# A change to a kernel

A Trainium2 kernel in raw Bass. Each change is traced through the code before it is run; then its result is given, and at the end why.

## The inputs

From the reference program:

~~~python
kernel_name = 'mk_adj_preln_d1_adj_r2_9495a3'
_drawn_inputs = setup_inputs
def setup_inputs(seed: int=0):
    np.random.seed(seed)
    _w = jnp.asarray
    def _rec_inputs():
        import jax
        import jax.numpy as jnp
        _gk = jax.random.key(seed)
        x = 7.22e-05 + 1 * jax.random.normal(jax.random.fold_in(_gk, 1), (8, 1024, 512), jnp.float32)
        _w = (1.0 + jnp.arange(1024, dtype=jnp.float32)) ** (-0.5)
        _w = _w / _w.mean()
        _pij = jnp.clip(0.00195312 * _w[:, None] * _w[None, :], 0.0, 1.0)
        _a = jax.random.uniform(jax.random.fold_in(_gk, 2), (8, 1024, 1024)) < _pij
        _a = jnp.logical_or(_a, jnp.eye(1024, dtype=bool))
        adj = _a.astype(jnp.int32)
        return (x, adj)
    x, adj = _rec_inputs()
    def _L0_gnn_setup():
        import jax, jax.numpy as jnp
        import numpy as np
        import math
        D_MODEL = 512
        N_HEADS = 16
        D_HEAD = D_MODEL // N_HEADS
        B, S = (4, 1024)
        key = jax.random.key(seed)
        ks = jax.random.split(key, 10)
        x = jax.random.normal(ks[0], (B, S, D_MODEL), dtype=jnp.float32)
        mask = jax.random.randint(ks[1], (B, S, S), 0, 2, dtype=jnp.int32)
        eye = jnp.eye(S, dtype=jnp.int32)[None]
        mask = jnp.maximum(mask, eye)
        std = 1.0 / math.sqrt(D_MODEL)
        Wq = jax.random.normal(ks[2], (D_MODEL, D_MODEL), dtype=jnp.float32) * std
        Wk = jax.random.normal(ks[3], (D_MODEL, D_MODEL), dtype=jnp.float32) * std
        Wv = jax.random.normal(ks[4], (D_MODEL, D_MODEL), dtype=jnp.float32) * std
        Wo = jax.random.normal(ks[5], (D_MODEL, D_MODEL), dtype=jnp.float32) * std
        bq = jnp.zeros((D_MODEL,), dtype=jnp.float32)
        bk = jnp.zeros((D_MODEL,), dtype=jnp.float32)
        bv = jnp.zeros((D_MODEL,), dtype=jnp.float32)
        bo = jnp.zeros((D_MODEL,), dtype=jnp.float32)
        return {'x': x, 'mask': mask, 'Wq': Wq, 'bq': bq, 'Wk': Wk, 'bk': bk, 'Wv': Wv, 'bv': bv, 'Wo': Wo, 'bo': bo}
    _L0_gnn_all = _L0_gnn_setup()
    _L0_gnn_in = {k: v for k, v in _L0_gnn_all.items() if k in ('Wq', 'bq', 'Wk', 'bk', 'Wv', 'bv', 'Wo', 'bo')}
    del _L0_gnn_all
    return {'x': x, 'adj': adj, 'L0_gnn_Wq': _L0_gnn_in['Wq'], 'L0_gnn_bq': _L0_gnn_in['bq'], 'L0_gnn_Wk': _L0_gnn_in['Wk'], 'L0_gnn_bk': _L0_gnn_in['bk'], 'L0_gnn_Wv': _L0_gnn_in['Wv'], 'L0_gnn_bv': _L0_gnn_in['bv'], 'L0_gnn_Wo': _L0_gnn_in['Wo'], 'L0_gnn_bo': _L0_gnn_in['bo']}
def setup_inputs(seed=0):
    import zlib
    import numpy as np
    out = dict(_drawn_inputs(seed))
    spreads = {'L0_gnn_bq': (0.0, 0.692),
     'L0_gnn_bk': (0.0, 0.8),
     'L0_gnn_bv': (0.0, 0.1),
     'L0_gnn_bo': (0.0, 0.1)}
    factors = {}
    for name, (base, spread) in spreads.items():
        noise = np.random.default_rng([zlib.crc32(name.encode()), seed]).standard_normal(out[name].shape)
        drawn = base * np.exp(spread * noise) if base else spread * noise
        out[name] = jnp.asarray(drawn.astype(out[name].dtype))
    for name, factor in factors.items():
        out[name] = (out[name] * factor).astype(out[name].dtype)
    return out
~~~

## The kernel

This version passes the check below. Parts that the changes do not touch are left out, as marked.

~~~python
import concourse.bass as bass
from concourse import mybir
from contextlib import ExitStack
B, S, D, H, P = 8, 1024, 512, 16, 128
DH = D // H
DC = D // P
QT = S // P
HG = P // DH
SCALE = float(DH) ** -0.5
EPS = 1e-5
MASKED = -1e30
F32 = mybir.dt.float32
# ... lines 13 to 16 left out
def general_attention(nc, flag, x, adj, Wq, bq, Wk, bk, Wv, bv, Wo, bo, ident, out, scratch):
    qT_s, kT_s, v_s, o_s = scratch
    ctx = ExitStack()
    with ctx:
        def sb(name, shape, dt=F32):
            return ctx.enter_context(nc.sbuf_tensor("g_" + name, shape, dt))
        def sem(name):
            return ctx.enter_context(nc.semaphore("g_" + name))
        w = [sb(n, [P, DC, D]) for n in ("wq", "wk", "wv", "wo")]
        bqk = [sb(n, [P, DC]) for n in ("bq", "bk")]
        bv_row, bo_row = sb("bv_row", [P, D]), sb("bo_row", [P, D])
        idt = sb("ident", [P, P])
# ... lines 29 to 37 left out
        bias = sb("bias", [P, QT, S])
# ... lines 39 to 48 left out
        ps = ctx.enter_context(nc.psum_tensor("g_ps", [P, 8, 512], F32))
# ... lines 50 to 57 left out
        gap = sb("gap", [P, 1])
# ... lines 59 to 70 left out
        x_t = x.rearrange("b (t p) d -> (b t) p d", p=P)
# ... lines 72 to 81 left out
        def _(sp):
# ... lines 83 to 117 left out
        def _(dve):
# ... lines 119 to 168 left out
        def _(act):
# ... lines 170 to 185 left out
        def _(pe):
# ... lines 187 to 229 left out
HALF = 512
UNITS = D // P
SWEEPS = S // HALF
PAIRS = HG // 2
TILES = SWEEPS * QT * PAIRS
SWEEP = QT * PAIRS
UP = 64.0
STACKED = 16 * 2 * P // DH
RING_KT = 4
# ... lines 239 to 244 left out
BIG = 1e30
PROJ = [("q", 0), ("q", 1), ("k", 0), ("k", 1), ("v", 0), ("v", 1)]
NORMS = ("n", 0)
PIECES = {"q": 12, "k": 12, "y": 12, "v": 48, "t": 4, "n": 16}
# ... lines 249 to 251 left out
SUMMED = {1: 0, 2: 2, 3: 4, 5: 6, 6: 8}
SUMS = 10
# ... lines 254 to 279 left out
STATS_AT = {(1, 15): 0, (1, 18): 1, (1, 21): 2, (1, 23): 3, (1, 26): 4, (1, 27): 5, (1, 28): 6, (1, 30): 7}
MEANS_AT, RSTD_AT, SHIFT_AT = (1, 31), (2, 1), (2, 5)
# ... lines 282 to 287 stand in the diff
def spread_out(chunk, slots):
    n = PIECES[chunk[2]]
    cuts = [n * i // len(slots) for i in range(len(slots) + 1)]
    return {at: (*chunk, a, z) for at, a, z in zip(slots, cuts, cuts[1:]) if a < z}
def chunk_plan():
    plan = {}
    for b in range(B):
        for up in range(UNITS):
# ... lines 296 to 302 left out
PLAN = chunk_plan()
SEQUENCE = [c[:4] for at in sorted(PLAN) for c in PLAN[at] if c[5] == PIECES[c[2]]]
ENDS = {c[:4]: at for at in PLAN for c in PLAN[at] if c[5] == PIECES[c[2]]}
def after_products(lag):
    table = {}
    for c in SEQUENCE:
        if c[2:] in lag[c[1]]:
# ... lines 310 to 319 stand in the diff
    return count(kinds, PRO_CHUNKS) + sum(c[2] in kinds for c in SEQUENCE[:SEQUENCE.index(chunk)])
def two_before(chunk):
    i = SEQUENCE.index(chunk)
    return SEQUENCE[i - 2] if i >= 2 else None
def fast_attention(nc, x, adjT, Wq, bq, Wk, bk, Wv, bv, Wo, bo, ident, headones, out, parts, flag):
    ctx = ExitStack()
    with ctx:
        def sb(name, shape, dt=F32):
            return ctx.enter_context(nc.sbuf_tensor(name, shape, dt))
        def sem(name):
            return ctx.enter_context(nc.semaphore(name))
# ... lines 331 to 333 left out
        b_in = sb("b_in", [P, 3, DC])
        b_up = sb("b_up", [P, 3, DC])
        bo_row = sb("bo_row", [P, D])
        idt = sb("idt", [P, P])
        head1 = sb("head1", [P, HG], BF16)
# ... lines 339 to 341 left out
        gap = sb("gap", [P, 1])
# ... lines 343 to 351 left out
        part = {c: sb(f"{c}_part", [P, 2, S], F16) for c in "qk"}
        squares = sb("squares", [P, 2, S], BF16)
        norms = sb("norms", [P, 2 * QT * HG])
        stack = {c: sb(f"{c}_stack", [P, 2, HG, S], F16) for c in "qk"}
        v_sb = sb("v_sb", [P, 2, QT, P])
        ring = sb("ring", [P, RING_KT * PAIRS, 2 * HALF])
        acc = sb("acc", [P, 2, PAIRS, 2 * HALF])
        o_raw = sb("o_raw", [P, S])
# ... lines 360 to 379 stand in the diff
        stored = [sem(f"stored_{k}") for k in range(X_SLOTS)]
        x_t = x.rearrange("b (t p) d -> b t p d", p=P)
# ... lines 382 to 386 left out
        def slot_of(kt, pair):
            return kt % RING_KT * PAIRS + pair
# ... lines 389 to 395 stand in the diff
            return acc[:, t // 4, t // 2 % 2, t % 2 * D:(t % 2 + 1) * D]
        def unit_no(b, up):
            return b * UNITS + up
# ... lines 399 to 406 left out
        def _(sp):
            def load_x(b, t):
                sp.dma_start(x_in[:, t % X_SLOTS, :], x_rows[bass.ds((b + 1) * QT + (t - QT), 1)].rearrange("a p d -> p (a d)"))\
                    .then_inc(x_loaded[t % X_SLOTS], 16)
# ... lines 411 to 417 stand in the diff
                                     parts[kind][:, hl, :].rearrange("(h p) n -> p h n", h=HG)).then_inc(s["stack_loaded"], 16)
            def load_edges(g, i):
# ... lines 420 to 455 stand in the diff
                    for j in range(TILES):
                        G = U * TILES + j
                        for g, _, kind, t in [c for c in LOW_AT.get(G - 1, ()) if c[2] == "y"]:
# ... lines 459 to 461 left out
                        for c in [c for c in HIGH_AT.get(G - 1, ()) if c[2] in "qk"]:
                            if c[3] == 1:
                                sp.wait_ge(s["high_ready"], chunk_no(SPLIT, c) + 1)
                                store_part(c[2], 0)
                        for c in [c for c in LOW_AT.get(G - 1, ()) if c[2] in "qk"]:
                            if c[3] == 1:
                                sp.wait_ge(s["low_ready"], chunk_no(SPLIT, c) + 1)
# ... lines 469 to 472 left out
                        for g, _, kind, t in [c for c in LOW_AT.get(G - 3, ()) if c[2] == "y"]:
# ... lines 474 to 476 left out
                            elif not last:
                                load_x(g + 1, t + X_SLOTS - QT)
                        for g, u, kind, t in [c for c in LOW_AT.get(G - 3, ()) if c[2] in "qk"]:
# ... lines 480 to 486 stand in the diff
                        if last:
                            continue
                        if up == 1 and first and j < X_SLOTS:
# ... lines 490 to 494 left out
                        for c in [c for c in SEQUENCE if c[2] == "t" and ENDS[c] == G - 1]:
                            g, _, _, t = c
                            sp.wait_ge(s["chunk_ready"], chunk_no(ALL, c) + 1)
                            load_x(*((g + 1, t + X_SLOTS) if t + X_SLOTS < QT else (g, t + X_SLOTS - QT)))
                        if up == UNITS - 1:
                            if j in (6, 8):
                                sp.wait_ge(s["mask_ready"], (b + 1) * 2 * QT - 2 + j // 8)
                                load_edges(b + 1, j // 8)
                            for i, m in enumerate(MASK_AT[UNITS - 1]):
                                if m == j - 1:
                                    sp.wait_ge(s["mask_ready"], (b + 1) * 2 * QT + i + 1)
                                    load_edges(b + 1, i + EDGE_SLOTS)
            graph(0, True, False)
# ... lines 508 to 510 left out
            for half in range(2):
                sp.wait_ge(s["den_done"], len(TERMS) * B * UNITS * SWEEPS)
                sp.dma_start(acc[:, half].rearrange("p a (c d) -> p (a c) d", d=D),
                             x_t[B - 1, QT // 2 * half:QT // 2 * (half + 1)].rearrange("t p d -> p t d")).then_inc(x_last_loaded[half], 16)
# ... lines 515 to 520 left out
        def _(pe):
            def bank_free(chunk):
# ... lines 523 to 525 left out
                elif kind == "v":
                    pe.wait_ge(s["v_ready"], chunk_no("v", chunk) + 1)
                elif kind == "y":
                    pe.wait_ge(s["y_ready"], chunk_no("y", chunk) + 1)
                else:
                    pe.wait_ge(s["norms_ready"], chunk_no("n", chunk) + 1)
            def chunk(b, up, kind, t, piece, to):
                U = unit_no(b, up)
                this = (b, up, kind, t)
                if piece == 0:
                    if kind == "q" and up == UNITS - 1:
                        pe.wait_ge(s["low_ready"], chunk_no(SPLIT, next(c for c in SEQUENCE if c[2] == "t" and c[0] == b and c[3] == t * QT // 2 + QT // 2 - 1)) + 1)
                    if kind == "t":
                        pe.wait_ge(s["x_normed"], (b + 1) * QT + t + 1)
                    if kind == "y":
                        pe.wait_ge(s["o_ready"], UNITS * b)
                    if kind == "n":
                        pe.wait_ge(s["squared"], 4 * (U + 2))
# ... lines 544 to 549 stand in the diff
            def products(kind, t, hg, piece, to, bank, tile):
                cols = slice(hg * P, (hg + 1) * P)
                for m in range(piece, to):
                    if kind == "t":
                        i = nc.tensor.transpose(bank[:, m * P:(m + 1) * P], tile[:, m * P:(m + 1) * P], idt[:])
                    elif kind in "qk":
                        k, c = divmod(m, DC)
                        w, h = ((w_hi, hT_hi), (w_hi, hT_lo), (w_lo, hT_hi))[k]
                        i = nc.tensor.matmul(bank, w[WQ if kind == "q" else WK][:, c, cols], h[:, c, t * HALF:(t + 1) * HALF],
                                             start=m == 0, stop=m == 3 * DC - 1)
                    elif kind == "v":
                        tt, km = divmod(m, 3 * DC)
                        k, c = divmod(km, DC)
                        w, h = ((w_hi, hT_hi), (w_lo, hT_hi), (w_hi, hT_lo))[k]
                        tok = slice((t * QT // 2 + tt) * P, (t * QT // 2 + tt + 1) * P)
                        i = nc.tensor.matmul(bank[:, tt * P:(tt + 1) * P], h[:, c, tok], w[WV][:, c, cols], start=km == 0, stop=km == 3 * DC - 1)
                    elif kind == "n":
                        jj, tt = divmod(m, QT)
                        i = nc.tensor.matmul(bank[:, m * HG:(m + 1) * HG], squares[:, jj, tt * P:(tt + 1) * P], head1[:], start=True, stop=True)
                    else:
                        k, c = divmod(m, DC)
                        w, o = ((w_hi, oT_hi), (w_lo, oT_hi), (w_hi, oT_lo))[k]
                        i = nc.tensor.matmul(bank, o[:, c, t * P:(t + 1) * P], w[WO][:, c, :], start=m == 0, stop=m == 3 * DC - 1)
                return i
            def scores(U, up, j):
# ... lines 575 to 582 stand in the diff
                    h = 2 * pair + hh
                    i = nc.tensor.matmul(ps_s(j)[:, hh, :], stack["k"][:, up % 2, h, kt * P:(kt + 1) * P],
                                         stack["q"][:, up % 2, h, half * HALF:(half + 1) * HALF], start=True, stop=True)
                i.then_inc(s["score_ready"], 1)
            def weighted(U, up, half, kt, very_first):
                V = U * SWEEPS + half
                if kt == 0:
                    if half == 0:
                        pe.wait_ge(s["v_ready"], 2 * (U + 1))
                    if not very_first:
                        pe.wait_ge(s["o_scaled"], V)
                pe.wait_ge(s["prob_ready"], V * SWEEP + PAIRS * (kt + 1))
# ... lines 595 to 614 left out
            def graph(b, first, last):
                for up in range(UNITS):
                    U = unit_no(b, up)
                    for j in range(TILES):
# ... lines 619 to 621 left out
                        elif not (last and up == UNITS - 1):
                            scores(U + 1, up + 1, 0)
                        if half == 0 and not (first and up == 0):
                            blocks(U - 1, up + 1, 1, r + SWEEP, False)
# ... lines 626 to 651 stand in the diff
            graph(B - 1, False, True)
            U = B * UNITS - 1
            for r in range(SWEEP, 2 * SWEEP):
                blocks(U, UNITS - 1, 1, r, False)
            pe.wait_ge(s["o_ready"], UNITS * B)
            for t in range(QT):
                products("y", t, 0, 0, PIECES["y"], ps[:, t, :], None).then_inc(s["chunk_ready"], 1)
        @block.scalar
        def _(act):
            def exp(U, j):
# ... lines 662 to 664 left out
                nc.scalar.activation(tile, tile, ACT.Exp, scale=SCALE / UP / UP).then_inc(s["prob_ready"], 1)
            def high(bank, kind, t, up, hg, stored_before, spare):
                half = slice(t * HALF, (t + 1) * HALF)
                if kind == "t":
                    nc.scalar.activation(hT_hi[:, :, t * P:(t + 1) * P], bank.rearrange("p (c n) -> p c n", n=P), ACT.Relu)\
# ... lines 670 to 676 stand in the diff
                    if spare is not None:
                        act.wait_ge(s["pv_done"], spare)
                    nc.scalar.activation(v_sb[:, (up + 1) % 2, t * QT // 2:(t + 1) * QT // 2, :], bank.rearrange("p (c n) -> p c n", n=P), ACT.Copy)\
                        .then_inc(s["v_ready"], 1)
            def square(ns, kind, t, normed):
                half = slice(t * HALF, (t + 1) * HALF)
                act.wait_ge(s["high_ready"], ns + 1)
                if normed is not None:
                    act.wait_ge(s["norms_ready"], normed)
                nc.scalar.activation(squares[:, "qk".index(kind), half], part[kind][:, 0, half], ACT.Square, scale=1 / UP).then_inc(s["squared"], 1)
# ... lines 687 to 696 left out
            def rstds(g):
                act.wait_ge(s["x_mean"], g + 1)
                nc.scalar.activation(rstd[:], mv[:, :, 1], ACT.Ln, bias=eps[:]).then_inc(s["ln_var"], 1)
                act.wait_ge(s["ln_var"], g + 1)
                nc.scalar.activation(rstd[:], rstd[:], ACT.Exp, scale=-0.5).then_inc(s["rstd_ready"], 1)
            def normalise(b, first, t):
# ... lines 703 to 706 left out
                nc.scalar.activation(tile, tile, ACT.Identity, bias=shift[:, t:t + 1], scale=rstd[:, t:t + 1]).then_inc(s["x_normed"], 1)
            def to_mask(g, i):
                half, kt = divmod(i, QT)
                act.wait_ge(edges_loaded[i % EDGE_SLOTS], 16 * (g * (2 * QT // EDGE_SLOTS) + i // EDGE_SLOTS + 1))
                nc.scalar.activation(mask[:, kt, half * HALF:(half + 1) * HALF], edges[:, i % EDGE_SLOTS, :].bitcast(U32), ACT.Relu,
                                     bias=big[:], scale=-BIG).then_inc(s["mask_ready"], 1)
            def graph(b, first, last):
                for up in range(UNITS):
# ... lines 715 to 720 stand in the diff
                            reciprocal(U * SWEEPS)
                        if j == O_HIGH_AT[up] and not (first and up == 0):
                            y_read = chunk_no(ALL, (b, 1, "y", QT - 1)) + 1 if up == 1 and not first else None
                            o_high(U - 1, (up - 1) % UNITS, y_read)
                        for c in HIGH_AT.get(U * TILES + j, ()):
# ... lines 726 to 737 stand in the diff
                            continue
                        if (up, j) == RSTD_AT:
                            rstds(b + 1)
                        if (up, j) in NORMALISE_AT:
                            normalise(b, first, NORMALISE_AT[up, j])
                        if up == UNITS - 1:
                            for i, m in enumerate(MASK_AT[UNITS - 1]):
                                if m == j:
# ... lines 746 to 765 stand in the diff
            graph(B - 1, False, True)
            U = B * UNITS - 1
            reciprocal(U * SWEEPS + 1)
            o_high(U, UNITS - 1, None)
        @block.vector
        def _(dve):
            def masked(U, j, very_first):
                half, r = divmod(j, SWEEP)
                kt, pair = divmod(r, PAIRS)
                V = U * SWEEPS + half
                before = (V - 1, kt + QT - RING_KT) if kt < RING_KT else (V, kt - RING_KT)
                if not (kt < RING_KT and very_first):
                    W, k = before
# ... lines 779 to 781 left out
                    else:
                        dve.wait_ge(s["sum_done"], SUMS * W + SUMMED[k if k in SUMMED else k + 1] + pair + 1)
# ... lines 784 to 787 left out
            def low(bank, ns, kind, t, hg, stored_before=None):
                half = slice(t * HALF, (t + 1) * HALF)
                dve.wait_ge(s["high_ready"], ns + 1)
                if kind == "t":
                    nc.vector.scalar_tensor_tensor(out=hT_lo[:, :, t * P:(t + 1) * P], in0=bank.rearrange("p (c n) -> p c n", n=P), scalar=0.0,
                                                   in1=hT_hi[:, :, t * P:(t + 1) * P], op0=ALU.max, op1=ALU.subtract).then_inc(s["low_ready"], 1)
# ... lines 794 to 800 stand in the diff
                dve.wait_ge(s["chunk_ready"], n + 1)
                nc.vector.tensor_tensor(norms[:], bank[:, 0:2 * QT * HG], norms[:], ALU.max).then_inc(s["norms_ready"], 1)
            def output(bank, n, g, t):
                dve.wait_ge(s["chunk_ready"], n + 1)
                dve.wait_ge(s["x_biased"], g * QT + t + 1)
                tile = x_in[:, t % X_SLOTS, :]
# ... lines 807 to 813 stand in the diff
                nc.vector.bn_stats(stats[:, t, :], tile).then_inc(s["x_stats"], 1)
            def means(g):
# ... lines 816 to 824 left out
            def scale_o(U, half):
                V = U * SWEEPS + half
# ... lines 827 to 829 left out
                nc.vector.tensor_tensor(o_raw[:, half * HALF:(half + 1) * HALF], ps[:, BANK_O, :], rden[:], ALU.mult).then_inc(s["o_scaled"], 1)
# ... lines 831 to 834 left out
            def graph(b, first, last):
                for up in range(UNITS):
                    U = unit_no(b, up)
                    for j in range(TILES):
# ... lines 839 to 844 stand in the diff
                            scale_o(U, 0)
                        if j == O_LOW_AT[up] and not (first and up == 0):
                            o_low(U - 1, (up - 1) % UNITS)
# ... lines 848 to 861 left out
                        for c in LOW_AT.get(U * TILES + j, ()):
                            g, u, kind, t = c
                            if kind == "n":
                                largest_norms(chunk_bank(c), chunk_no(ALL, c))
# ... lines 866 to 872 stand in the diff
            nc.vector.memset(norms[:], 0.0).then_inc(s["const_ready"], 1)
            def weights_low(n):
                dve.wait_ge(s["w_hi_ready"], n + 1)
                nc.vector.scalar_tensor_tensor(out=w_lo[n][:], in0=staging(n), scalar=UP, in1=w_hi[n][:], op0=ALU.mult, op1=ALU.subtract)\
                    .then_inc(s["w_lo_ready"], 1)
            def normalise_first(t):
                if t == 0:
                    dve.wait_ge(s["rstd_ready"], 1)
                nc.vector.tensor_scalar(x_first(t), x_first(t), mv[:, t, 0:1], rstd[:, t:t + 1], ALU.subtract, ALU.mult).then_inc(s["x_normed"], 1)
# ... lines 882 to 908 stand in the diff
            graph(B - 1, False, True)
            U = B * UNITS - 1
# ... lines 911 to 913 left out
            for t in range(QT):
                dve.wait_ge(s["chunk_ready"], base + t + 1)
                dve.wait_ge(s["x_biased"], (B - 1) * QT + t + 1)
                nc.vector.scalar_tensor_tensor(out=x_last(t), in0=ps[:, t, :], scalar=1 / UP / UP, in1=x_last(t),
                                               op0=ALU.mult, op1=ALU.add).then_inc(s["y_ready"], 1)
# ... lines 919 to 930 left out
        def _(pool):
            def sums(U, j, very_first):
                half, r = divmod(j, SWEEP)
                kt, pair = divmod(r, PAIRS)
                V = U * SWEEPS + half
                group, n = kt // 4, SUMS * V + SUMMED[kt] + pair
                pool.wait_ge(s["prob_ready"], U * TILES + j + 1)
# ... lines 938 to 943 stand in the diff
                nc.gpsimd.tensor_tensor(acc[:, group, pair, :], first_of, ring[:, slot_of(kt, pair), :], ALU.add).then_inc(s["sum_done"], 1)
            def bias_x(b, first, g, t):
                if b is None:
# ... lines 947 to 950 left out
                nc.gpsimd.tensor_tensor(tile, tile, bo_row[:], ALU.add).then_inc(s["x_biased"], 1)
            def graph(b, first, last):
                for up in range(UNITS):
                    U = unit_no(b, up)
                    for j in range(TILES):
                        if not first:
                            if (up, j) in BIAS_AT:
# ... lines 958 to 964 stand in the diff
            graph(B - 1, False, True)
            for t in range(QT):
# ... lines 967 to 969 left out
def program(nc, x, adj, adjT, Wq, bq, Wk, bk, Wv, bv, bv_cols, Wo, bo, ident, headones, out):
    scratch = [nc.dram_tensor(n, shape, F32, kind="Internal").ap()
               for n, shape in (("qT_s", [B, D, S]), ("kT_s", [B, D, S]), ("v_s", [B, S, D]), ("o_s", [B, S, D]))]
    parts = {c: nc.dram_tensor(c + "_parts", [P, 2, S], F16, kind="Internal").ap() for c in "qk"}
# ... lines 974 to 994 left out
~~~

## The check

Each version is built for the chip and then run in the instruction-level simulator with its race detector on. The run must end, and the outputs must be finite and agree with the reference within bounds. A version can fail by a data race, a semaphore race, a deadlock, NaN or inf, wrong values, a read of memory that it has not written, or a refusal by the build. The simulator fills memory that was never written with NaN and refuses most reads of bytes that still belong to an earlier tile.

## Change 1, to the kernel above

~~~diff
--- before.py
+++ after.py
@@ -282,6 +282,7 @@
 NORMALISE_AT = {(2, 5): 0, (2, 7): 1, (2, 9): 2, (2, 11): 3, (2, 19): 4, (2, 28): 5, (2, 30): 6, (3, 6): 7}
 BIAS_AT = {(0, 5): 0, (0, 7): 1, (0, 10): 2, (0, 11): 3, (0, 22): 4, (0, 26): 5, (0, 29): 6, (1, 0): 7}
 MASK_AT = {3: [17, 18, 20, 22, 23, 25, 27, 29], 0: [1, 4, 5, 7, 11, 12, 14, 15]}
+MASK_FIRST = [13, 15, 17, 19, 21, 23, 25, 27]
 RECIPROCAL_AT, SCALE_O_AT = 2, 5
 O_HIGH_AT, O_LOW_AT = [5, 15, 6, 5], [7, 19, 13, 7]
 EDGE_SLOTS = 2
@@ -310,10 +311,13 @@
             table.setdefault(ENDS[c] + lag[c[1]][c[2:]], []).append(c)
     return table
 HIGH_AT, SQUARE_AT, LOW_AT = (after_products(lag) for lag in (HIGH_AFTER, SQUARE_AFTER, LOW_AFTER))
-PRO_CHUNKS = [("t", n) for n in range(QT)] + PROJ + [NORMS]
-WEIGHTS_AFTER = {("t", 3): 2, ("t", 7): 3}
+PRO_CHUNKS = [("t", n) for n in range(QT)] + [("q", 0), ("k", 0), ("q", 1), ("k", 1), ("v", 0), NORMS, ("v", 1)]
+EARLY_BANK_OF = [4, 5, 6, 7, 0, 1, 2, 3, 4, 5, 6, 7, 4, 6, 5]
+BANK_LEFT_BY = {("q", 0): ("t", 0), ("k", 0): ("t", 1), ("q", 1): ("t", 2), ("k", 1): ("t", 3), ("v", 0): ("q", 0), NORMS: ("q", 1), ("v", 1): ("k", 0)}
 ALL = "qkvtyn"
 SPLIT = "qkt"
+EARLY_LOWS = [("t", 0), ("t", 1), ("t", 2), ("t", 3), ("q", 0), ("k", 0), ("t", 4), ("t", 5), ("t", 6), ("t", 7), ("q", 1), ("k", 1)]
+LOWS_BEFORE = {c: n + 1 for n, c in enumerate(EARLY_LOWS)}
 def count(kinds, chunks):
     return sum(c[0] in kinds for c in chunks)
 def chunk_no(kinds, chunk):
@@ -360,20 +364,19 @@
         rden = sb("rden", [P, HALF])
         ps = ctx.enter_context(nc.psum_tensor("ps", [P, 8, HALF], F32))
         BANK_O, BANK_D, BANK_M = 4, 5, 6
-        EARLY_BANK, EARLY_BANKS = 4, 4
         def ps_s(j):
             return ps[:, 2 * (j % 2):2 * (j % 2) + 2, :]
         def chunk_bank(chunk):
             return ps[:, BANK_M + SEQUENCE.index(chunk) % 2, :]
         def early_bank(m):
-            return ps[:, EARLY_BANK + m % EARLY_BANKS, :]
-        names = ("w_loaded_0 w_loaded_1 x_first_0 x_first_1 x_last_0 x_last_1 q_high_stored k_high_stored q_low_stored k_low_stored w_hi_ready w_lo_ready const_ready const_loaded "
+            return ps[:, EARLY_BANK_OF[m], :]
+        names = ("w_loaded_0 w_loaded_1 w_loaded_2 w_loaded_3 x_first_0 x_first_1 x_first_2 x_first_3 x_last_0 x_last_1 q_high_stored k_high_stored q_low_stored k_low_stored w_hi_ready w_lo_ready const_ready ident_loaded biases_loaded const_loaded q_first_stored k_first_stored first_half_stacked second_half_stacked "
                  "stack_loaded chunk_ready high_ready low_ready v_ready norms_ready squared score_ready score_masked prob_ready "
                  "pv_done sum_done den_done ln_done rden_ready o_scaled o_hi_ready o_ready mask_ready x_stats x_mean ln_var rstd_ready shift_ready "
                  "x_normed x_biased y_ready limits_ready limits_everywhere verdict_step")
         s = {n: sem(n) for n in names.split()}
-        w_loaded = [s["w_loaded_0"], s["w_loaded_1"]]
-        x_first_loaded = [s["x_first_0"], s["x_first_1"]]
+        w_loaded = [s[f"w_loaded_{n}"] for n in range(4)]
+        x_first_loaded = [s[f"x_first_{n}"] for n in range(4)]
         x_last_loaded = [s["x_last_0"], s["x_last_1"]]
         x_loaded = [sem(f"x_loaded_{k}") for k in range(X_SLOTS)]
         edges_loaded = [sem(f"edges_loaded_{k}") for k in range(EDGE_SLOTS)]
@@ -389,7 +392,8 @@
         def head_of(tile, h):
             return tile[:, h % 2 * HALF:(h % 2 + 1) * HALF]
         def staging(n):
-            return ring[:, 4 * (n % 2):4 * (n % 2) + 2, :].rearrange("p a (c n) -> p (a c) n", n=D)
+            tile = ring[:, 4 * n:4 * n + 2, :] if n < 2 else acc[:, n - 2, :, :]
+            return tile.rearrange("p a (c n) -> p (a c) n", n=D)
         def x_first(t):
             return ring[:, (2, 3, 6, 7)[t // 2], t % 2 * D:(t % 2 + 1) * D]
         def x_last(t):
@@ -411,7 +415,7 @@
             def store_part(kind, hl):
                 sp.dma_start(parts[kind][:, hl, :], part[kind][:, hl, :]).then_inc(s[f"{kind}_{('high', 'low')[hl]}_stored"], 16)
             def load_stack(U, parity, kind, hl):
-                sp.wait_ge(s[f"{kind}_{('high', 'low')[hl]}_stored"], 16 * (U + 1))
+                sp.wait_ge(s[f"{kind}_{('high', 'low')[hl]}_stored"], 16 * U)
                 for quarter, which in enumerate({"q": (0, 1, 0, 1), "k": (0, 0, 1, 1)}[kind]):
                     if which == hl:
                         sp.dma_start(stack[kind][quarter * DH:(quarter + 1) * DH, parity, :, :],
@@ -420,36 +424,39 @@
                 half, kt = divmod(i, QT)
                 sp.dma_start(edges[:, i % EDGE_SLOTS, :], adj_t[at(g), kt, :, half * HALF:(half + 1) * HALF].rearrange("a p q -> p (a q)"))\
                     .then_inc(edges_loaded[i % EDGE_SLOTS], 16)
+            def store_first(kind, half):
+                tokens = slice(half * HALF, (half + 1) * HALF)
+                sp.dma_start(parts[kind][:, :, tokens], part[kind][:, :, tokens]).then_inc(s[kind + "_first_stored"], 16)
+            def load_first(kind, half):
+                tokens = slice(half * HALF, (half + 1) * HALF)
+                sp.wait_ge(s[kind + "_first_stored"], 16 * (half + 1))
+                for quarter, hl in enumerate({"q": (0, 1, 0, 1), "k": (0, 0, 1, 1)}[kind]):
+                    sp.dma_start(stack[kind][quarter * DH:(quarter + 1) * DH, 0, :, tokens],
+                                 parts[kind][:, hl, tokens].rearrange("(h p) n -> p h n", h=HG))\
+                        .then_inc(s[("first_half_stacked", "second_half_stacked")[half]], 16)
             def load_weights(n):
-                if n >= 2:
-                    sp.wait_ge(s["w_lo_ready"], n - 1)
-                sp.dma_start(staging(n), (Wq, Wk, Wv, Wo)[n].rearrange("(c p) n -> p c n", p=P)).then_inc(w_loaded[n % 2], 16)
-            for half in range(2):
-                sp.dma_start(ring[:, 2 + 4 * half:4 + 4 * half, :].rearrange("p a (c d) -> p (a c) d", d=D),
-                             x_t[0, QT // 2 * half:QT // 2 * (half + 1)].rearrange("t p d -> p t d")).then_inc(x_first_loaded[half], 16)
+                sp.dma_start(staging(n), (Wq, Wk, Wv, Wo)[n].rearrange("(c p) n -> p c n", p=P)).then_inc(w_loaded[n], 16)
+            for n in range(4):
+                sp.dma_start(ring[:, (2, 3, 6, 7)[n], :].rearrange("p (c d) -> p c d", d=D), x_t[0, 2 * n:2 * n + 2].rearrange("t p d -> p t d"))\
+                    .then_inc(x_first_loaded[n], 16)
             load_weights(0)
             load_weights(1)
-            for m, bias in enumerate((bq, bk, bv)):
-                sp.dma_start(b_in[:, m, :], bias).then_inc(s["const_loaded"], 16)
-            sp.dma_start(bo_row[:], bo.partition_broadcast(P)).then_inc(s["const_loaded"], 16)
-            sp.dma_start(idt[:], ident).then_inc(s["const_loaded"], 16)
-            sp.dma_start(head1[:], headones).then_inc(s["const_loaded"], 16)
             load_edges(0, 0)
+            load_weights(2)
             load_edges(0, 1)
-            load_weights(2)
             load_weights(3)
-            for i in range(2, QT):
-                sp.wait_ge(s["mask_ready"], i - 1)
-                load_edges(0, i)
-            for n, kind in enumerate("qk"):
-                sp.wait_ge(s["low_ready"], QT + 2 * n + 2)
-                for hl in range(2):
-                    store_part(kind, hl)
-                for hl in range(2):
-                    load_stack(0, 0, kind, hl)
-            for i in range(QT, QT + 2):
-                sp.wait_ge(s["mask_ready"], i - 1)
-                load_edges(0, i)
+            for n, (half, kind) in enumerate(((0, "q"), (0, "k"), (1, "q"), (1, "k"))):
+                sp.wait_ge(s["low_ready"], {0: QT // 2 + 1, 1: QT // 2 + 2, 2: QT + 3, 3: QT + 4}[n])
+                store_first(kind, half)
+                if n == 1:
+                    load_first("q", 0)
+                    load_first("k", 0)
+                if n == 3:
+                    load_first("q", 1)
+                if n >= 2:
+                    sp.wait_ge(s["mask_ready"], n - 1)
+                    load_edges(0, n)
+            load_first("k", 1)
             def graph(b, first, last):
                 for up in range(UNITS):
                     U = unit_no(b, up)
@@ -480,7 +487,11 @@
                             if t == 1:
                                 load_stack(unit_no(g, u) + 1, (u + 1) % 2, kind, 1)
                         if up == 0:
-                            for i, m in enumerate(MASK_AT[0]):
+                            kt = j // PAIRS + 1
+                            if first and j % PAIRS == 0 and 2 <= kt < QT:
+                                sp.wait_ge(s["mask_ready"], kt + 1)
+                                load_edges(0, kt + EDGE_SLOTS)
+                            for i, m in enumerate(MASK_FIRST if first else MASK_AT[0]):
                                 if m == j - 1 and QT + i + EDGE_SLOTS < 2 * QT:
                                     sp.wait_ge(s["mask_ready"], b * 2 * QT + QT + i + 1)
                                     load_edges(b, QT + i + EDGE_SLOTS)
@@ -544,6 +555,10 @@
                     before = two_before(this)
                     if before:
                         bank_free(before)
+                    elif SEQUENCE.index(this) == 0:
+                        pe.wait_ge(s["norms_ready"], 1)
+                    else:
+                        pe.wait_ge(s["low_ready"], QT + 4)
                 i = products(kind, t, (up + 1) % UNITS, piece, to, chunk_bank(this), x_in[:, t % X_SLOTS, :])
                 if to == PIECES[kind]:
                     i.then_inc(s["chunk_ready"], 1)
@@ -575,8 +590,13 @@
                 half, r = divmod(j, SWEEP)
                 kt, pair = divmod(r, PAIRS)
                 T = U * TILES + j
-                if j == 0:
-                    pe.wait_ge(s["stack_loaded"], STACKED * (U + 1))
+                if U == 0:
+                    if j == 0:
+                        pe.wait_ge(s["first_half_stacked"], 16 * 8)
+                    if j == QT:
+                        pe.wait_ge(s["second_half_stacked"], 16 * 8)
+                elif j == 0:
+                    pe.wait_ge(s["stack_loaded"], STACKED * U)
                 if not (isinstance(T, int) and T < 2):
                     pe.wait_ge(s["score_masked"], T - 1)
                 for hh in range(2):
@@ -626,26 +646,39 @@
                         if half == 1:
                             blocks(U, up, 0, r + SWEEP, first and up == 0)
                         blocks(U, up, half, r, first and up == 0 and half == 0)
+                        if first and up == 0 and j == 0:
+                            early("v", 1)
+                        if first and up == 0 and j == 1:
+                            pe.wait_ge(s["w_lo_ready"], 4)
                         for run in PLAN.get(U * TILES + j, ()):
                             chunk(*run)
-            pe.wait_ge(s["const_loaded"], 16 * 6)
-            for m, (kind, t) in enumerate(PRO_CHUNKS):
-                if (kind, t) in PROJ[::2]:
-                    pe.wait_ge(s["w_lo_ready"], "qkv".index(kind) + 1)
+            def early(kind, t):
+                m = PRO_CHUNKS.index((kind, t))
+                bank = early_bank(m)
                 if kind == "t":
                     pe.wait_ge(s["x_normed"], t + 1)
-                if kind == "q" and t == 0:
-                    pe.wait_ge(s["low_ready"], QT)
+                else:
+                    pe.wait_ge(s["low_ready"], LOWS_BEFORE[BANK_LEFT_BY[kind, t]])
                 if kind == "n":
                     pe.wait_ge(s["squared"], 4)
-                if m >= EARLY_BANKS:
-                    pe.wait_ge(s["low_ready"], m - EARLY_BANKS + 1)
-                products(kind, t, 0, 0, PIECES[kind], early_bank(m), x_first(t)).then_inc(s["chunk_ready"], 1)
-            pe.wait_ge(s["w_lo_ready"], 4)
-            pe.wait_ge(s["low_ready"], QT + 4)
-            pe.wait_ge(s["v_ready"], 2)
-            pe.wait_ge(s["norms_ready"], 1)
+                if kind in "qk":
+                    pe.wait_ge(s["high_ready"], QT // 2 * (t + 1) + (2 if t else 0))
+                    products(kind, t, 0, 0, DC, bank, None)
+                    pe.wait_ge(s["low_ready"], LOWS_BEFORE["t", QT // 2 * (t + 1) - 1])
+                    products(kind, t, 0, DC, 2 * DC, bank, None)
+                    pe.wait_ge(s["w_lo_ready"], "qk".index(kind) + 1)
+                    products(kind, t, 0, 2 * DC, 3 * DC, bank, None).then_inc(s["chunk_ready"], 1)
+                else:
+                    if kind == "v":
+                        pe.wait_ge(s["w_lo_ready"], 3)
+                    products(kind, t, 0, 0, PIECES[kind], bank, x_first(t) if kind == "t" else None).then_inc(s["chunk_ready"], 1)
+            pe.wait_ge(s["ident_loaded"], 16)
+            for kind, t in PRO_CHUNKS[:QT + 4]:
+                early(kind, t)
             scores(0, 0, 0)
+            early("v", 0)
+            pe.wait_ge(s["const_loaded"], 16 * 2)
+            early("n", 0)
             graph(0, True, False)
             for b in range(1, B - 1):
                 graph(b, False, False)
@@ -670,7 +703,7 @@
                         .then_inc(s["high_ready"], 1)
                 elif kind in "qk":
                     if stored_before is not None:
-                        act.wait_ge(s[kind + "_high_stored"], stored_before)
+                        act.wait_ge(s[kind + ("_high_stored" if stored_before else "_first_stored")], stored_before or 2 * 16)
                     m = "qk".index(kind)
                     nc.scalar.activation(part[kind][:, 0, half], bank, ACT.Identity, bias=b_up[:, m, hg:hg + 1]).then_inc(s["high_ready"], 1)
                 else:
@@ -715,6 +748,8 @@
                     U = unit_no(b, up)
                     for j in range(TILES):
                         exp(U, j)
+                        if first and up == 0 and j == 0:
+                            early_high("v", 1)
                         if j == RECIPROCAL_AT and not (first and up == 0):
                             reciprocal(U * SWEEPS - 1)
                         if j == SWEEP + RECIPROCAL_AT:
@@ -726,12 +761,12 @@
                             g, u, kind, t = c
                             W = unit_no(g, u)
                             act.wait_ge(s["chunk_ready"], chunk_no(ALL, c) + 1)
-                            high(chunk_bank(c), kind, t, u, (u + 1) % UNITS, 16 * (W + 1), 8 * SWEEPS * W if W else None)
+                            high(chunk_bank(c), kind, t, u, (u + 1) % UNITS, 16 * W, 8 * SWEEPS * W if W else None)
                         for c in SQUARE_AT.get(U * TILES + j, ()):
                             g, u, kind, t = c
                             square(chunk_no(SPLIT, c), kind, t, chunk_no("n", (g, u, *NORMS)))
                         if up == 0:
-                            for i, m in enumerate(MASK_AT[0]):
+                            for i, m in enumerate(MASK_FIRST if first else MASK_AT[0]):
                                 if m == j:
                                     to_mask(b, QT + i)
                         if last:
@@ -746,20 +781,37 @@
                                     to_mask(b + 1, i)
             nc.scalar.preload_act_table_set("natural_log_exp_and_others")
             def weights_high(n):
-                act.wait_ge(w_loaded[n % 2], 16 * (n // 2 + 1))
+                act.wait_ge(w_loaded[n], 16)
                 nc.scalar.activation(w_hi[n][:], staging(n), ACT.Copy, scale=UP).then_inc(s["w_hi_ready"], 1)
+            def early_high(kind, t):
+                m = PRO_CHUNKS.index((kind, t))
+                act.wait_ge(s["chunk_ready"], m + 1)
+                high(early_bank(m), kind, t, -1, 0, None, None)
+            act.dma_start(idt[:], ident).then_inc(s["ident_loaded"], 16)
+            for m, bias in enumerate((bq, bk, bv)):
+                act.dma_start(b_in[:, m, :], bias).then_inc(s["biases_loaded"], 16)
+            act.dma_start(head1[:], headones).then_inc(s["const_loaded"], 16)
+            act.dma_start(bo_row[:], bo.partition_broadcast(P)).then_inc(s["const_loaded"], 16)
+            act.wait_ge(s["const_ready"], 4)
+            rstds(0)
             weights_high(0)
+            for t in range(QT // 2):
+                early_high("t", t)
             weights_high(1)
-            act.wait_ge(s["const_ready"], 6)
-            rstds(0)
-            for m, (kind, t) in enumerate(PRO_CHUNKS):
-                if kind in "qkvt":
-                    act.wait_ge(s["chunk_ready"], m + 1)
-                    high(early_bank(m), kind, t, -1, 0, None, None)
-                if (kind, t) in WEIGHTS_AFTER:
-                    weights_high(WEIGHTS_AFTER[kind, t])
-                if kind in "qk":
-                    square(m, kind, t, None)
+            for t in range(QT // 2, QT):
+                early_high("t", t)
+            act.wait_ge(s["const_ready"], 5)
+            early_high("q", 0)
+            weights_high(2)
+            early_high("k", 0)
+            square(QT, "q", 0, None)
+            square(QT + 1, "k", 0, None)
+            early_high("q", 1)
+            square(QT + 2, "q", 1, None)
+            early_high("k", 1)
+            square(QT + 3, "k", 1, None)
+            weights_high(3)
+            early_high("v", 0)
             graph(0, True, False)
             for b in range(1, B - 1):
                 graph(b, False, False)
@@ -794,7 +846,7 @@
                 else:
                     m = "qk".index(kind)
                     if stored_before is not None:
-                        dve.wait_ge(s[kind + "_low_stored"], stored_before)
+                        dve.wait_ge(s[kind + ("_low_stored" if stored_before else "_first_stored")], stored_before or 2 * 16)
                     nc.vector.scalar_tensor_tensor(out=part[kind][:, 1, half], in0=bank, scalar=b_up[:, m, hg:hg + 1],
                                                    in1=part[kind][:, 0, half], op0=ALU.add, op1=ALU.subtract).then_inc(s["low_ready"], 1)
             def largest_norms(bank, n):
@@ -807,7 +859,7 @@
                 nc.vector.scalar_tensor_tensor(out=tile, in0=bank, scalar=1 / UP / UP, in1=tile, op0=ALU.mult, op1=ALU.add).then_inc(s["y_ready"], 1)
             def statistic(b, first, g, t):
                 if b is None:
-                    dve.wait_ge(x_first_loaded[t // (QT // 2)], 16)
+                    dve.wait_ge(x_first_loaded[t // 2], 16)
                 else:
                     x_landed(dve, b, first, "s", t)
                 tile = x_first(t) if b is None else x_in[:, t % X_SLOTS, :]
@@ -839,6 +891,10 @@
                         if up == 0 and j % PAIRS == 0:
                             dve.wait_ge(s["mask_ready"], b * 2 * QT + j // PAIRS + 1)
                         masked(U, j, first and up == 0 and j < SWEEP)
+                        if first and up == 0 and j == 0:
+                            largest_norms(early_bank(PRO_CHUNKS.index(NORMS)), PRO_CHUNKS.index(NORMS))
+                        if first and up == 0 and j % PAIRS == 1 and 2 <= j // PAIRS + 2 < QT:
+                            to_mask_first(j // PAIRS + 2)
                         if j == SCALE_O_AT and not (first and up == 0):
                             scale_o(U - 1, 1)
                         if j == SWEEP + SCALE_O_AT:
@@ -866,7 +922,7 @@
                             elif kind == "y":
                                 output(chunk_bank(c), chunk_no(ALL, c), g - 1, t)
                             else:
-                                low(chunk_bank(c), chunk_no(SPLIT, c), kind, t, (u + 1) % UNITS, 16 * (unit_no(g, u) + 1))
+                                low(chunk_bank(c), chunk_no(SPLIT, c), kind, t, (u + 1) % UNITS, 16 * unit_no(g, u))
             nc.vector.memset(eps[:], EPS).then_inc(s["const_ready"], 1)
             nc.vector.memset(big[:], BIG).then_inc(s["const_ready"], 1)
             nc.vector.memset(ones[:], 1.0).then_inc(s["const_ready"], 1)
@@ -882,27 +938,31 @@
             def to_mask_first(kt):
                 dve.wait_ge(edges_loaded[kt % EDGE_SLOTS], 16 * (kt // EDGE_SLOTS + 1))
                 nc.vector.tensor_scalar(mask[:, kt, 0:HALF], edges[:, kt % EDGE_SLOTS, :], 0.0, BIG, ALU.is_equal, ALU.mult).then_inc(s["mask_ready"], 1)
+            def early_low(kind, t):
+                m = PRO_CHUNKS.index((kind, t))
+                low(early_bank(m), m, kind, t, 0)
             for t in range(QT):
                 statistic(None, True, 0, t)
-            dve.wait_ge(s["const_loaded"], 16 * 6)
-            nc.vector.tensor_scalar(b_up[:], b_in[:], UP, None, ALU.mult).then_inc(s["const_ready"], 1)
-            nc.vector.memset(gap[:], 0.0).then_inc(s["const_ready"], 1)
-            dve.wait_ge(s["const_ready"], 6)
             means(0)
-            weights_low(0)
             for t in range(QT):
                 normalise_first(t)
+            for t in range(QT // 2):
+                early_low("t", t)
+            weights_low(0)
+            dve.wait_ge(s["biases_loaded"], 16 * 3)
+            nc.vector.tensor_scalar(b_up[:], b_in[:], UP, None, ALU.mult).then_inc(s["const_ready"], 1)
             weights_low(1)
+            dve.wait_ge(s["const_ready"], 5)
+            early_low("q", 0)
+            early_low("k", 0)
+            for t in range(QT // 2, QT):
+                early_low("t", t)
             to_mask_first(0)
-            for m, (kind, t) in enumerate(PRO_CHUNKS):
-                if kind in SPLIT:
-                    low(early_bank(m), m, kind, t, 0)
-                if kind == "n":
-                    largest_norms(early_bank(m), m)
-                if (kind, t) in WEIGHTS_AFTER:
-                    weights_low(WEIGHTS_AFTER[kind, t])
-                if kind == "t" and t:
-                    to_mask_first(t)
+            to_mask_first(1)
+            early_low("q", 1)
+            weights_low(2)
+            early_low("k", 1)
+            weights_low(3)
             graph(0, True, False)
             for b in range(1, B - 1):
                 graph(b, False, False)
@@ -938,6 +998,8 @@
                 begins = kt % 4 == 1
                 if begins and pair == 0 and not very_first:
                     pool.wait_ge(s["den_done"], len(TERMS) * (V - 1) + group + 1)
+                if begins and pair == 0 and very_first:
+                    pool.wait_ge(s["w_lo_ready"], 3 + group)
                 if not begins:
                     pool.wait_ge(s["sum_done"], n - 1)
                 first_of = ring[:, slot_of(kt - 1, pair), :] if begins else acc[:, group, pair, :]
@@ -958,7 +1020,7 @@
                                 bias_x(b, first, b - 1, BIAS_AT[up, j])
                         if j % SWEEP // PAIRS in SUMMED:
                             sums(U, j, first and up == 0 and j < SWEEP)
-            pool.wait_ge(s["const_loaded"], 16 * 6)
+            pool.wait_ge(s["const_loaded"], 16 * 2)
             graph(0, True, False)
             for b in range(1, B - 1):
                 graph(b, False, False)
~~~

### Trace

1. Hunks in order.
- `MASK_FIRST`: new ACT mask slots for graph 0.
- `PRO_CHUNKS`: reordered to 15 chunks. `EARLY_BANK_OF`, `BANK_LEFT_BY`, `EARLY_LOWS` and `LOWS_BEFORE` replace the four-bank rotation.
- Semaphores: one per weight and per x pair, plus split constant, first-store and half-stack semaphores.
- `staging(n)`: weights 2 and 3 move to `acc`.
- SP: `load_stack` waits `16 * U`; `store_first` and `load_first` handle unit 0; edge loads are spread into the graph.
- PE: bank waits for the first two planned chunks; `scores` waits per half; `early()` replaces the prologue; `early("v", 1)` moves to j=0.
- ACT: constant DMAs move here; weights, highs and squares are reordered.
- DVE: lows, weights and masks are reordered; the `gap` memset is dropped; `largest_norms` moves to j=0.
- Pool: waits `w_lo_ready` before the first writes of `acc`.

2. Do the bank table and the lows agree? t0..t7 take banks 4,5,6,7,0,1,2,3; q0=4, k0=5, q1=6, k1=7, v0=4, n=6, v1=5. `BANK_LEFT_BY` names t0, t1, t2, t3, q0, q1, k0 as the previous users, which matches. DVE issues lows t0-3, q0, k0, t4-7, q1, k1, which is `EARLY_LOWS`. A low follows its high through `high_ready`, so the count covers both readers. Scores 0 and 1 use banks 0-3, last held by t4..t7; `early("k", 1)` has already waited `LOWS_BEFORE["t", 7]` = 10. Those banks are free.

3. Do the `high_ready` counts agree? PE and ACT both run t0..t7, q0, k0, q1, k1, giving numbers 0..11. `early_low` passes m as `ns`, so q0 waits 9 and k1 waits 12. For q1 the PE waits 8+2 = 10, reached after k0's high. The numbering holds.

4. Constants: the memsets of eps, big, ones and norms raise `const_ready` to 4, and `b_up` makes 5. ACT waits 4 before `rstds(0)` and 5 before q0's high. `idt` waits `ident_loaded` 16. `head1` and `bo_row` make `const_loaded` 32, awaited by PE before n and by Pool. Any readers of `gap` in this function would stand in left-out lines, so the dropped memset is undecided.

5. Weights, operand by operand. PE reads for q0 `w_hi[WQ]` with `h = hT_hi` in `products(kind, t, 0, 0, DC, bank, None)`. The wait before it is `high_ready >= 4`. ACT issues `weights_high(0)`, then highs t0..t3. The Trainium skill's PSUM page calls the ScalarE queue strict FIFO, and the fourth high increments after `weights_high(0)` in that queue. So q0's stationary operand is behind the wait.

6. What covers `w_hi[WK]` for k0? ACT's order is
`weights_high(0)`, highs t0..t3, `weights_high(1)`, highs t4..t7.
The write of `w_hi[1]` comes after the fourth high. The PE waits for k0 are:
- `low_ready >= LOWS_BEFORE["t", 1]` = 2;
- `high_ready >= QT // 2 * 1 + 0` = 4;
- then at once `products("k", 0, 0, 0, DC, ...)`, with k=0 giving `(w_hi, hT_hi)` and `w[WK]`.
`high_ready` = 4 is reached before `weights_high(1)` even starts. The wait `w_lo_ready >= 2`, which would imply `w_hi_ready >= 2` through `weights_low(1)`, stands only before the third run, `2 * DC` to `3 * DC`.

7. Could an earlier PE wait supply the edge? Transposes t0..t7 waited `ident_loaded` and `x_normed` up to 8; `normalise_first` on DVE depends on `rstd_ready`, which precedes `weights_high(0)`. q0 waited `low_ready` 1, `high_ready` 4, `low_ready` `LOWS_BEFORE["t", 3]` = 4, and `w_lo_ready` 1. The DVE instruction behind that last value, `weights_low(0)`, waited only `w_hi_ready >= 1`. k0's later wait is for `low_ready` 4 again. None needs anything after t3's high on ACT. PE never waits on `w_hi_ready` in the printed prologue. `weights_high(1)` itself waits `w_loaded[1]`, a DMA that nothing on PE's path awaits.

8. Can it be excused by time? PE must get through q0, held by `weights_low(0)`, so `weights_high(1)` will often be finished by then. That is duration, not order: if Wk lands late, k0 multiplies never-written bytes. The removed line `pe.wait_ge(s["w_lo_ready"], "qkv".index(kind) + 1)` stood before all of k0's products and had carried this edge. The definitions of `WQ` and `WK` are left out, but `load_weights` lists Wq, Wk as 0, 1 and the index order `"qk".index(kind) + 1` agrees. The read of `w_hi[1]` and its write are unordered.

9. Remaining weights: k1 waits `high_ready` 10, past `weights_high(1)`. v0 waits `w_lo_ready` 3, so `w_hi[2]` is done, and v1 follows. `WO` is behind `w_lo_ready` 4 at j=1. Only k0 is bare.

10. Staging in `acc`: Pool's first write of group 0 waits `w_lo_ready` 3 and group 1 waits 4, after both readers of each staging tile. Ring slots 0, 1, 4, 5 are overwritten by `masked` on DVE after its wait for `score_ready`, which PE raises behind `w_lo_ready` 2, so after `weights_low(0)` and `weights_low(1)`, and by then the ACT reads have signalled.

11. First stacks: q0 and k0 lows are counts 5 and 6, q1 and k1 are 11 and 12, which are SP's numbers. Each half makes 4+4 DMAs, so 128. PE waits half one at j=0 and half two at j=8, where kt=4 first reads tokens from 512. Later units use `STACKED * U` and `16 * U`, shifted together. For W=0 the value 0 picks `_first_stored` 32, both first stores.

12. Masks: DVE does 0 and 1 before the graph and kt=2..7 at j=1,3,..,11; SP reloads kt+2 after `mask_ready` kt+1. ACT takes over at j=13 after `exp(13)`, behind DVE's last mask at j=11. Mask 8 is needed at j=16 and issued at j=13.

13. `early("v", 1)` follows `blocks` at j=0, and `weighted` at kt=0 waits `v_ready` 2. Whether `blocks` calls `weighted` at r=0 is left out, so that deadlock cannot be asserted.

14. Weighing: the missing order on `w_hi[WK]` before k0's first four matmuls exists on every schedule and is met in the prologue, ahead of the undecided `blocks` question. The forecast is that the race detector reports PE's read against ACT's `weights_high(1)`. Should the sim really run PE early, the same spot would read unwritten bytes, which is less likely given the durations.

Verdict before the run: it fails with a data race (chance of passing: 14 in 100).

### Result

The version failed with a data race.

~~~text
RaceCondition: Single-core race (core 0)
READ(wk_hi) without proper synchronization with prior op WRITE(wk_hi) which is Activation instruction #14, but this READ is only synchronized with Activation instructions through #13.
Prior Instruction I-14842 : ACT Activation wait:S[w_loaded_1]>=16 out=[dt.float16@wk_hi_set:[[2048, 128], [1, 2048]]] in=[dt.float32@ring_set+4096:[[8192, 128], [1, 2048]], 0, 64, 0] func=ActivationFunctionType.Copy  update:S[w_hi_ready]++1
Current Instruction I-1495 :  PE Matmult wait:S[high_ready]>=4 out=[dt.float32@ps_set+2560:[[4096, 128], [1, 512]]] in=[dt.float16@hT_hi_set:[[4096, 128], [1, 512]], dt.float16@wk_hi_set:[[2048, 128], [1, 128]]] start_tensor_calc=True stop_tensor_calc=False tile_size=(128, 128) tile_position=(0, 0) 
~~~

## Trying a fix

Step 6 found it: Activation #14 is `weights_high(1)`, the writer of `wk_hi`, while the PE's `S[high_ready]>=4` reaches only #13, high t3. A repair must put `w_hi_ready` 2 before k0's first run; the other weight reads already have their edge.

~~~diff
--- before.py
+++ after.py
@@ -663,4 +663,5 @@
                     pe.wait_ge(s["squared"], 4)
                 if kind in "qk":
+                    pe.wait_ge(s["w_hi_ready"], "qk".index(kind) + 1)
                     pe.wait_ge(s["high_ready"], QT // 2 * (t + 1) + (2 if t else 0))
                     products(kind, t, 0, 0, DC, bank, None)
~~~

The wait asks 1 for q and 2 for k, so k0 starts after `weights_high(1)`. No cycle arises: that instruction needs `w_loaded[1]` and the highs of t0 to t3, whose transposes the PE issued earlier. All increments of `w_hi_ready` come in order from ACT, so later ones do not race. What remains is a fault hidden behind the first: any readers of `gap` and the body of `blocks` are not printed. The rest of the counts agree, so passing is likely. Chance of passing: 83 in 100.

The patched version passed the check.

The run confirms that the added wait removes the reported race and that no other fault showed in the check; a chip did not run it. The patch cures the fault: k0 now starts behind `weights_high(1)`. The early start is otherwise kept, since q0's wait for 1 was already implied and of k0's three runs only the third waits `w_lo_ready` 2.

## Why change 1 failed

The deciding rule is in the Trainium skill's architecture page: engines run in parallel and synchronize only through semaphores. Of ACT's own work, a wait on one ACT count therefore covers only what ACT issued up to the instruction that brings that count.

In the original kernel `pe.wait_ge(s["w_lo_ready"], "qkv".index(kind) + 1)` came before all of k0's products, and `weights_low(1)` itself waits `w_hi_ready` 2. Without that order, a chip could read a partly written or unwritten weight if Wk lands late; not run.

The trace in hindsight. Step 6 decided it. Step 7 closed the indirect routes, and step 9's finding that only k0 is bare agrees with the patch, whose wait adds new order for k0 alone.

Steps 4 and 13 left doubts on left-out lines: any readers of `gap` and the body of `blocks`. The patched version keeps both the dropped memset and `early("v", 1)` after `blocks` at j=0, and it passed, so neither led to a failure in the check. The failing run itself shows only the race on `wk_hi`.

To carry over. When a wait on derived data (`w_lo_ready`) is moved later to let part of the work start early, check for every operand of the early part which remaining wait covers its write: directly, in the producer engine's new instruction order up to the awaited count, or through what another engine on the awaited path has itself waited for.
